# A change to a kernel

A Trainium2 kernel in raw Bass. Each change is traced through the code before it is run; then its result is given, and at the end why.

## The inputs

From the reference program:

~~~python
kernel_name = 'mk_sandwich_d1_jaxref_r8_07be8e'
~~~

The reference program's inputs, by name, type and shape:

~~~text
L0_attn_hidden_states: float32 [8, 512, 128]
L0_attn_Wq: float32 [256, 128]
L0_attn_Wk: float32 [256, 128]
L0_attn_Wv: float32 [1024, 128]
L0_attn_Wo: float32 [128, 1024]
L0_attn_g_weight: float32 [64]
L0_ffn_Wqkv: float32 [6, 128, 3072]
L0_ffn_q_scale: float32 [6, 64]
L0_ffn_k_scale: float32 [6, 64]
L0_ffn_Wo: float32 [6, 1024, 128]
L0_ffn_ln_g: float32 [6, 128]
L0_ffn_ln_b: float32 [6, 128]
L0_ffn_W1: float32 [6, 128, 682]
L0_ffn_b1: float32 [6, 682]
L0_ffn_W2: float32 [6, 341, 128]
L0_ffn_b2: float32 [6, 128]
~~~

## The kernel

This version passes the check below. Parts that the changes do not touch are left out, as marked.

~~~python
from contextlib import ExitStack
import numpy as np
import concourse.bass as bass
from concourse import mybir
F32 = mybir.dt.float32
F32R = mybir.dt.float32r
BF16 = mybir.dt.bfloat16
ACT = mybir.ActivationFunctionType
ALU = mybir.AluOpType
AX_X = mybir.AxisListType.X
NB, L, D = 8, 512, 128
DEPTH = 6
F1 = 341
# ... lines 14 to 24 stand in the diff
def constants():
    c = np.zeros((128, CONST_COLS), np.float32)
    def part(n):
        o, w = CONST[n]
        return c[:, o:o + w]
    eye = np.eye(128, dtype=np.float32)
    part("ident")[:] = eye
    part("cm")[:] = eye - np.float32(1.0 / 128)
    part("om")[:] = 1.0 / 128
# ... lines 34 to 41 stand in the diff
                part("hsel")[64 * s:64 * s + 64, 32 * k + base + 2 * k + s] = 1.0
    for j in range(3):
        for i in range(4):
# ... lines 45 to 51 stand in the diff
    for i in range(8):
# ... lines 53 to 62 stand in the diff
    freqs = (t[:, None] * inv_freq[None, :]).astype(np.float32)
    base = ((half + 0.4 * 64) / (1.4 * 64)).astype(np.float64)
    power = (np.arange(L) - L // 2) / 16.0
    scale = base[None, :] ** power[:, None]
    cos, sin = np.cos(freqs.astype(np.float64)), np.sin(freqs.astype(np.float64))
    sgn = np.where(np.arange(64) < 32, 1.0, -1.0)
    def dims(a):
        return np.concatenate([a, a], 1)
# ... lines 71 to 83 stand in the diff
    def __init__(self, eng):
        self.eng, self.used, self.sem, self.val = eng, False, None, 0
class Queues:
# ... lines 87 to 89 left out
    def op(self, eng, fn, *after, sem=None):
        tok = Tok(eng)
# ... lines 92 to 97 left out
        self.q[eng].append((fn, flat, tok, sem, self.phase))
        return tok
    def number(self, new_sem):
        sems, counts = {}, {}
        for eng, ops in self.q.items():
            for fn, after, tok, sem, phase in ops:
                if sem is None and not tok.used:
                    continue
                key = sem if sem is not None else (eng, phase)
                if key not in sems:
                    sems[key] = new_sem("s_" + "_".join(str(x) for x in (key if isinstance(key, tuple) else (key,))))
                    counts[key] = 0
                counts[key] += 16 if sem is not None else 1
                tok.sem, tok.val = sems[key], counts[key]
                tok.key = key
    def emit(self, eng, e):
        seen = {}
        for fn, after, tok, sem, phase in self.q[eng]:
# ... lines 116 to 122 left out
            if tok.sem is not None:
                ins.then_inc(tok.sem, 16 if sem is not None else 1)
class Slot:
    def __init__(self, buf, ring=None):
        self.buf, self.ring, self.after, self.n = buf, ring, [], 0
# ... lines 128 to 132 left out
        self.after = toks
# ... lines 134 to 136 left out
class Ring:
    def __init__(self, bufs):
        self.idle = []
        for n, b in enumerate(bufs):
            s = Slot(b, self.idle)
            s.n = n
            self.idle.append(s)
    def take(self):
        assert self.idle, "every buffer is in use"
        s = self.idle.pop(0)
        return s, s.after
def i_activation(*a, **k):
    return lambda e: e.activation(*a, **k)
def i_copy(*a, **k):
    return lambda e: e.copy(*a, **k)
def i_memset(*a, **k):
    return lambda e: e.memset(*a, **k)
# ... lines 154 to 157 left out
def i_tensor_copy(*a, **k):
    return lambda e: e.tensor_copy(*a, **k)
def i_tensor_reduce(*a, **k):
    return lambda e: e.tensor_reduce(*a, **k)
def i_tensor_scalar(*a, **k):
    return lambda e: e.tensor_scalar(*a, **k)
def i_tensor_tensor(*a, **k):
    return lambda e: e.tensor_tensor(*a, **k)
def i_transpose(*a, **k):
    return lambda e: e.transpose(*a, **k)
def mm(o, lhsT, rhs, start=True, stop=True, **kw):
    return lambda e: e.matmul(o, lhsT, rhs, start=start, stop=stop, **kw)
def run(*gens):
    gens = list(gens)
    while gens:
        for g in list(gens):
            if not steps(g):
                gens.remove(g)
# ... lines 176 to 180 left out
def steps(g, n=1):
    for _ in range(n):
        try:
            next(g)
        except StopIteration:
            return False
    return True
def build(nc, xin, cst, awq, awk, awv, awo, wqkv, wo, w1, w2, vec, out):
    with ExitStack() as ctx:
        def sb(name, shape, dt=F32, c=ctx):
# ... lines 191 to 197 stand in the diff
        WO = sb("WO", [128, 8, 128])
        W1H = sb("W1H", [128, 2 * F1], F32R)
# ... lines 200 to 230 stand in the diff
        q = Queues()
        op = q.op
        def pe(fn, *a):
            return op("pe", fn, *a)
        def act(fn, *a):
            return op("act", fn, *a)
        def dve(fn, *a):
            return op("dve", fn, *a)
        def pool(fn, *a):
            return op("pool", fn, *a)
        def dma(o, i, key, *a):
            return op("sp", lambda e: e.dma_start(o, i), *a, sem=key)
        def split(eng, hi, lo, src, *a):
            t1 = act(i_copy(hi, src), *a)
            t2 = eng(i_tensor_tensor(lo, src, hi.bitcast(F32), ALU.subtract), t1)
            return [t1, t2]
        def mm3(o, lh, ll, rh, rl, *a):
            pe(mm(o, lh, rh, True, False), *a)
            pe(mm(o, lh, rl, False, False), *a)
            return pe(mm(o, ll, rh, False, True), *a)
        t_c = dma(C[:, :], cst[:, 0:KEPT], "c")
        t_v = dma(VEC[:, :, :], vec, "v")
        n_sel = CONST_COLS - KEPT
        t_s = dma(Vf[:, 0:n_sel], cst[:, KEPT:CONST_COLS], "c2")
        t_aq = dma(Vf[:, 2304:2560], awq, "w0")
# ... lines 256 to 280 stand in the diff
            v, r, u, w = (nt[:, i, 0:n] for i in range(4))
            t = act(i_activation(u, v, ACT.Ln), *a)
            t = act(i_activation(r, u, ACT.Exp, scale=-0.5), t)
            t = dve(i_tensor_tensor(u, v, r, ALU.mult), t)
            t = dve(i_scalar_tensor_tensor(u, u, -0.5, r, ALU.mult, ALU.mult), t)
            return dve(i_scalar_tensor_tensor(w, u, 1.5, r, ALU.add, ALU.mult), t)
# ... lines 287 to 291 left out
        def variance(dst, src, *a, keep=None):
            g, f = G.take()
            p = pe(mm(g.buf[:, :], cmt, src), *a, f, t_c)
            sq, f = Qr.take()
            t_sq = act(i_activation(sq.buf[:, :], g.buf[:, :], ACT.Square), p, f)
            g.free = [t_sq]
            if keep is not None:
                g.after += keep_copy(keep, g)
            yield
            g2, f = G.take()
            for k in range(4):
                p = pe(mm(g2.buf[:, k:k + 1], sq.buf[:, 128 * k:128 * k + 128], cn("om")), t_sq, f)
            sq.free = [p]
            t = dve(i_tensor_scalar(dst, g2.buf[:, 0:4], EPS, None, ALU.add), p, *a)
            g2.free = [t]
            yield
            return t
# ... lines 309 to 311 left out
        def norm(src, *a):
            nt, f1 = Nr.take()
            xc, f2 = Tr.take()
            keep = {"xc": xc, "f": f2}
            t = yield from variance(nt.buf[:, 0, 0:4], src, *a, f1, keep=keep)
            t = rsqrt(nt.buf, 4, t)
            yield
# ... lines 319 to 327 stand in the diff
            h, f = Tr.take()
            t1 = act(i_copy(h.buf[:, :].bitcast(F32R), w.buf[:, :]), t, f)
            r, f = Rr.take()
            t2 = dve(i_scalar_tensor_tensor(r.buf[:, :], h.buf[:, :], cn("hilo")[:, 2:3], w.buf[:, :], ALU.mult, ALU.add), t1, f)
# ... lines 332 to 334 left out
        def inverse_roots(slot, op0, s0, op1, s1, p, between=None):
            v, f = Tr.take()
            t = dve(i_tensor_scalar(v.buf[:, :], slot.buf[:, :], s0, s1, op0, op1) if op1 is not None else
                    i_tensor_scalar(v.buf[:, :], slot.buf[:, :], s0, None, op0), p, f)
            slot.free = [t]
            u, f = Tr.take()
            t = act(i_activation(u.buf[:, :], v.buf[:, :], ACT.Ln), t, f)
            r, f = Tr.take()
            t = act(i_activation(r.buf[:, :], u.buf[:, :], ACT.Exp, scale=-0.5), t, f)
            yield
            if between:
                between()
            t = dve(i_tensor_tensor(u.buf[:, :], v.buf[:, :], r.buf[:, :], ALU.mult), t)
            v.free = [t]
            t = dve(i_scalar_tensor_tensor(u.buf[:, :], u.buf[:, :], -0.5, r.buf[:, :], ALU.mult, ALU.mult), t)
            t = dve(i_scalar_tensor_tensor(r.buf[:, :], u.buf[:, :], 1.5, r.buf[:, :], ALU.add, ALU.mult), t)
            u.free = [t]
            yield
            return two_parts(r, t)
        def inverses(slot, p):
# ... lines 355 to 360 left out
            slot.free = [t]
            t = dve(i_scalar_tensor_tensor(r.buf[:, :], u.buf[:, :], 2.0, r.buf[:, :], ALU.add, ALU.mult), t)
# ... lines 363 to 365 left out
        def pair_rows(r, i, *a):
            g, f = G.take()
            return g, pe(mm(g.buf[:, :], bselr[:, 128 * i:128 * i + 128], r.buf[:, :]), c2, *a, f)
# ... lines 369 to 375 stand in the diff
            t_x = dma(s0.buf[:, :].rearrange("p (a d) -> p a d", a=4), xin[b].rearrange("(a p) d -> p a d", p=128),
                      f"x{b % 2}", f)
            g, f = G.take()
            for i in range(4):
                p = pe(i_transpose(g.buf[:, 128 * i:128 * i + 128], s0.buf[:, 128 * i:128 * i + 128], ident), t_x, t_c, f)
            xa, f = Tr.take()
            s0.free = [p]
            t_xa = act(i_copy(xa.buf[:, :], g.buf[:, :]), p, f)
            g.free = [t_xa]
            xa_of[b] = (xa, t_xa)
            yield
            xc, gr, t = yield from norm(xa.buf[:, :], t_xa)
# ... lines 388 to 400 stand in the diff
                    c = slice(1024 * n + 128 * hp, 1024 * n + 128 * hp + 128)
                    g, f = G.take()
                    p = mm3(g.buf[:, :], WH[:, c], WL[:, c], xh, xl, t_xs, t_wa, f)
                    h, f = Tr.take()
                    t = act(i_copy(h.buf[:, :].bitcast(F32R), g.buf[:, :]), p, f)
                    t = dve(i_scalar_tensor_tensor(dst[:, hp, :], h.buf[:, :], cn("hilo")[:, n:n + 1], g.buf[:, :],
                                                   ALU.mult, ALU.add), t, sa["k"][hp])
                    g.free = [t]
                    h.free = [t]
                    toks.append(t)
                    yield
# ... lines 412 to 418 stand in the diff
                    c = slice(2048 + 512 * n, 2560 + 512 * n)
                    k = slice(128 * i, 128 * i + 128)
                    g, f = G.take()
                    p = mm3(g.buf[:, :], xh[:, k], xl[:, k], WH[:, c], WL[:, c], t_xs, t_wa, f)
                    t = act(i_copy(V[:, i, 512 * n:512 * n + 512], g.buf[:, :]), p, sa["v"])
                    g.free = [t]
                    toks.append(t)
# ... lines 426 to 432 left out
            t = dve(i_tensor_copy(cumt[:, :], g.buf[:, 0:32]), p, sa["cum"])
# ... lines 434 to 436 left out
        def a_attend(b):
            t_v_ready, t_cum = v_of[b]
            t_y, ss = [], []
            f_ss = ssb.free
            for hp in range(8):
                f_y = yb.free
                for j in range(4):
                    pts = []
                    n = L - 128 * j
                    for s in range(2):
                        st, f = S.take()
                        r0 = 64 * s
                        p = pe(mm(st.buf[:, 0:n], KA[r0:r0 + 64, hp, 128 * j:128 * j + 128], QA[r0:r0 + 64, hp, 128 * j:512]),
                               qa_ready[(b, hp)], f)
                        pt, f = Pr.take()
                        t = act(i_activation(pt.buf[:, 0:n], st.buf[:, 0:n], ACT.Square, bias=1.0, scale=0.25), p, f)
                        st.free = [t]
                        t2 = dve(i_scalar_tensor_tensor(pt.buf[:, 0:128], pt.buf[:, 0:128], 1.0, cn("tri"),
                                                        ALU.add, ALU.mult), t)
# ... lines 456 to 459 left out
                    for s in range(2):
                        h = 2 * hp + s
                        pt, tt = pts[s]
                        p2 = pe(mm(yb.buf[64 * s:64 * s + 64, 128 * j:512], V[:, j, 64 * h:64 * h + 64], pt.buf[:, 0:n],
                                   j == 0, j == 3), tt, t_v_ready, f_y)
                    for s in range(2):
                        pts[s][0].free = [p2]
                cb = cumt[:, 4 * hp:4 * hp + 4].rearrange("p (a o) -> p a o", o=1).broadcast_to([128, 4, 128])
                d = dve(i_tensor_tensor(AO[:, hp, :].rearrange("p (a c) -> p a c", a=4),
                                        yb.buf[:, :].rearrange("p (a c) -> p a c", a=4), cb, ALU.add), p2, t_cum, sa["ao"])
                yb.free = [d]
                sq, f = Qr.take()
                a = act(i_activation(sq.buf[:, :], AO[:, hp, :], ACT.Square), d, f)
                ss.append((sq, a))
# ... lines 474 to 480 stand in the diff
                if hp == 3:
                    yield True
            sa["v"] = p2
            sa["cum"] = t_y[-1]
            r, t = yield from inverse_roots(ssb, ALU.mult, 1.0 / 64, ALU.add, 4 * EPS, p)
# ... lines 486 to 496 left out
        def a_out(b):
# ... lines 498 to 506 left out
            xc, gr, t = yield from norm(z.buf[:, :], t_z)
            m = dve(i_tensor_tensor(z.buf[:, :], xc.buf[:, :], gr.buf[:, :], ALU.mult), t)
            xc.free = [m]
            gr.free = [m]
            t_x1 = pool(i_tensor_tensor(xa.buf[:, :], xa.buf[:, :], z.buf[:, :], ALU.add), m, t_xa)
            x1_store[b] = dma(x1d[:, b, :], xa.buf[:, :], f"x1s{b}", t_x1)
            z.free = [t_x1]
# ... lines 514 to 521 stand in the diff
            yield
        def a_next(b):
            yield from a_load(b)
            yield from a_qk(b, 0)
        run(a_next(0))
        run(a_v(0))
        for b in range(NB):
            att = a_attend(b)
            gens = []
            if b:
                gens = [a_out(b - 1)]
                steps(gens[0], 1)
            run(until(att), a_qk(b, 1), *gens)
            run(att, *([a_next(b + 1)] if b + 1 < NB else []))
            if b + 1 < NB:
                run(a_v(b + 1))
# ... lines 538 to 544 stand in the diff
            t = dma(Vf[:, 0:3072], wqkv[layer], "w4", stage_free)
            t_w["1d"] = dma(Vf[:, 3072:3072 + 2 * F1], w1[layer], "w6", stage_free)
            toks = []
            for c in range(0, 3072, 512):
                toks += split(dve, WH[:, c:c + 512], WL[:, c:c + 512], Vf[:, c:c + 512], t, wh_done)
# ... lines 550 to 560 left out
        for layer in range(DEPTH):
            q.phase += 1
            v_ready, qk_ready, wq_reads = {}, {}, []
            t_wq = t_w["qkv"]
            if layer:
                act(lambda e: e.preload_act_table_set("natural_log_exp_and_others"))
            st["v"] = [t_w["1"] + t_wq] * 2
# ... lines 568 to 606 stand in the diff
                    return p
                for i in range(4):
                    hp = 4 * hf + i
# ... lines 610 to 653 stand in the diff
                    if i == 3:
                        r.free = [p]
                    yield
# ... lines 657 to 680 stand in the diff
                ep = pool(i_tensor_tensor(
                    er.buf[:, :].rearrange("p (a c) -> p a c", a=16),
                    mt.buf[0:32, 32:64].rearrange("p (o c) -> p o c", o=1).broadcast_to([32, 16, 32]),
# ... lines 684 to 718 stand in the diff
                yield
# ... lines 720 to 726 stand in the diff
                    if i == 3:
                        r.free = [p]
                    yield
                g, f = G.take()
# ... lines 731 to 737 stand in the diff
                wo_done[:] = [p]
# ... lines 739 to 790 stand in the diff
                g, p = spread(VAR[:, 3, 4 * b:4 * b + 4], t_r)
                var_reads.append(p)
                t = dve(i_tensor_tensor(xc.buf[:, :], xc.buf[:, :], g.buf[:, :], ALU.mult), t, p)
                g.free = [t]
# ... lines 795 to 803 stand in the diff
                    ga, f = G.take()
                    pa = mm3(ga.buf[0:n, :], W1H[:, o:o + n], W1L[:, o:o + n], xh, xl, t_xs, t_w["1"], f)
                    gg, f = G.take()
                    o += F1
                    pg = mm3(gg.buf[0:n, :], W1H[:, o:o + n], W1L[:, o:o + n], xh, xl, f)
                    h, f = Tr.take()
                    a = act(i_activation(h.buf[0:n, :], gg.buf[0:n, :], ACT.Gelu, bias=VEC[0:n, layer, 5 + i:6 + i]), pg, f)
# ... lines 811 to 814 left out
                    hs.append((h, d))
                    yield
                xs.free = [pg]
                w1_reads.append(pg)
                g, f = S.take()
                for i, (o, n) in enumerate(FP):
# ... lines 821 to 827 stand in the diff
                x_ready[b] = [d1, d2]
                w2_reads.append(p)
# ... lines 830 to 835 left out
            gens = [ffn(b) for b in range(NB)]
# ... lines 837 to 847 left out
            if more:
                run(loader)
                w12_done = [w1_reads[-1], w2_reads[-1]]
                finish_w1(layer + 1)
            st["var"] = var_reads
        q.phase += 1
        outs = []
# ... lines 855 to 862 stand in the diff
            xc, gr, t = yield from norm(u.buf[:, :], [a1, a2])
            m = dve(i_tensor_tensor(xc.buf[:, :], xc.buf[:, :], gr.buf[:, :], ALU.mult), t)
            gr.free = [m]
            m = pool(i_tensor_tensor(r.buf[:, :], r.buf[:, :], xc.buf[:, :], ALU.add), m, t_r)
            xc.free = [m]
# ... lines 868 to 884 left out
        def _(e):
            q.emit("sp", e)
        @block.tensor
        def _(e):
            q.emit("pe", e)
        @block.vector
        def _(e):
            q.emit("dve", e)
        @block.scalar
        def _(e):
            q.emit("act", e)
        @block.gpsimd
        def _(e):
            q.emit("pool", e)
def kernel(**inputs):
# ... lines 900 to 926 left out
    for name, a in data:
        a = _np.ascontiguousarray(a)
        arrays["in_" + name] = a
        args.append(nc.dram_tensor("in_" + name, a.shape, _mybir.dt.from_np(a.dtype), kind="ExternalInput").ap())
# ... lines 931 to 934 left out
~~~

## The check

Each version is built for the chip and then run in the instruction-level simulator with its race detector on. The run must end, and the outputs must be finite and agree with the reference within bounds. A version can fail by a data race, a semaphore race, a deadlock, NaN or inf, wrong values, a read of memory that it has not written, or a refusal by the build. The simulator fills memory that was never written with NaN and refuses most reads of bytes that still belong to an earlier tile.

## Change 1, to the kernel above

~~~diff
--- before.py
+++ after.py
@@ -14,11 +14,10 @@
 FP = [(0, 114), (114, 114), (228, 113)]
 EPS = 1e-5
 NEG = -1.0e30
-QB = [(96 * t, min(96, L - 96 * t)) for t in range(6)]
 CONST = {}
 CONST_COLS = 0
-for _n, _w in (("ident", 128), ("cm", 128), ("om", 1), ("one", 1), ("tri", 128), ("hsel", 64), ("osel", 64), ("cum", 12),
-               ("mske", 16), ("hilo", 3), ("tab", 2048), ("nsel", 256), ("bsel", 1536), ("mask", 512)):
+for _n, _w in (("ident", 128), ("cm", 128), ("om", 1), ("one", 1), ("tri", 128), ("hsel", 64), ("ssel", 64), ("cum", 12),
+               ("mske", 16), ("hilo", 3), ("tab", 2048), ("nsel", 256), ("bsel", 1024), ("mask", 480), ("kneg", 288)):
     CONST[_n] = (CONST_COLS, _w)
     CONST_COLS += _w
 KEPT = CONST["nsel"][0]
@@ -34,8 +33,8 @@
     r = np.arange(128)
     part("one")[:] = 1.0
     part("tri")[:] = r[:, None] <= r[None, :]
-    part("osel")[:, 0:32] = np.arange(32) % 16 != 1
-    part("osel")[:, 32:64] = np.arange(32) % 16 == 1
+    for i in range(2):
+        part("ssel")[:, 32 * i:32 * i + 32] = (r[:, None] // 64 + i) % 2 == np.arange(32)[None, :] % 2
     for k in range(2):
         for base in (0, 16):
             for s in range(2):
@@ -45,7 +44,11 @@
             part("cum")[:, 4 * j + i] = float(i > j)
     for p in range(32):
         part("mske")[p, p % 16] = 1.0
-        part("nsel")[p, 128 * (p // 16):128 * (p // 16) + 128] = -1.0
+        for i in range(2):
+            o = 128 * i + 64 * ((p // 16 + p % 16 // 2 + i) % 2)
+            part("nsel")[p, o:o + 64] = -1.0
+            part("kneg")[i, p] = (p // 16 + p % 16 // 2) % 2 == i
+        part("kneg")[2, p] = p % 2
     part("hilo")[:, 0] = -1.0 * (r % 64 // 16 == 1)
     part("hilo")[:, 1] = -1.0 * (r % 64 // 16 == 2)
     part("hilo")[:, 2] = -1.0 * (r % 32 >= 16)
@@ -53,10 +56,6 @@
         for s in range(2):
             for base in (0, 16):
                 part("bsel")[32 * (i % 4) + 2 * (i // 4) + s + base, 128 * i + 64 * s:128 * i + 64 * s + 64] = 1.0
-    for h in range(8):
-        for base in (0, 16):
-            o = 1024 + 64 * h
-            part("bsel")[32 * (h % 4) + h // 4 + base, o:o + 64] = 1.0
     half = np.arange(0, 64, 2, dtype=np.float32)
     inv_freq = (1.0 / np.float32(10000.0) ** (half / np.float32(64))).astype(np.float32)
     t = np.arange(L, dtype=np.float32)
@@ -71,13 +70,12 @@
     tabs = [dims(cos * scale) * 8.0, dims(sin * scale) * sgn * 8.0, dims(cos / scale), dims(sin / scale) * sgn]
     for i, a in enumerate(tabs):
         part("tab")[:, 512 * i:512 * i + 512] = np.concatenate([a.T, a.T], 0)
-    m = np.full((128, L), NEG, np.float32)
-    for ti, (q0, nq) in enumerate(QB):
-        for q in range(q0, q0 + nq):
-            for rr in range(128):
-                j = q0 - 32 + rr
-                if 0 <= j < L and 0 <= q - j <= 32:
-                    m[rr, q] = 0.0
+    d = np.arange(96)[None, :] - (r % 64)[:, None]
+    m = np.tile(np.where((d >= 0) & (d <= 32), 0.0, NEG), (1, 5))
+    for i in range(2):
+        part("kneg")[i, 32 + 64 * (1 - i):96 + 64 * (1 - i)] = NEG
+        part("kneg")[i, 160 + 64 * i:224 + 64 * i] = NEG
+    part("kneg")[2, 160:288] = NEG
     part("mask")[:] = m
     return c
 class Tok:
@@ -191,7 +189,7 @@
             return c.enter_context(nc.sbuf_tensor(name, shape, dt))
         x1d = nc.dram_tensor("x1_scratch", (128, NB, L), F32, kind="Internal").ap()
         bank = [ctx.enter_context(nc.psum_tensor(f"bank{i}", [128, 512], F32)) for i in range(8)]
-        X = sb("X", [128, NB, L + 33])
+        X = sb("X", [128, NB, L + 1])
         C = sb("C", [128, KEPT])
         WH = sb("WH", [128, 3072], F32R)
         WL = sb("WL", [128, 3072], F32R)
@@ -200,31 +198,37 @@
         W1L = sb("W1L", [128, 2 * F1], F32R)
         W2 = sb("W2", [128, 3, 128])
         VEC = sb("VEC", [128, DEPTH, 16])
-        V = sb("V", [128, 6, 1024])
+        VB = sb("VB", [128, 9, 512])
         AO = sb("AO", [128, 8, L])
         nselr = sb("nselr", [32, 256], F32R)
-        bselr = sb("bselr", [128, 1536], F32R)
+        bselr = sb("bselr", [128, 1024], F32R)
         identb = sb("identb", [128, 128], BF16)
-        maskb = sb("maskb", [128, L], BF16)
+        zb = sb("zb", [1, L], BF16)
+        maskb = sb("maskb", [128, 480], BF16)
+        knegb = sb("knegb", [3, 288], BF16)
         cumt = sb("cumt", [128, 32])
         VAR = sb("VAR", [128, 4, 32])
-        Tr = Ring([sb(f"T{i}", [128, L]) for i in range(11)])
+        Tr = Ring([sb(f"T{i}", [128, L]) for i in range(14)])
         Qr = Ring([sb(f"sq{i}", [128, L]) for i in range(5)])
         Rr = Ring([sb(f"R{i}", [128, L], F32R) for i in range(2)])
-        Xr = Ring([(sb(f"XH{i}", [128, L + 33], F32R), sb(f"XL{i}", [128, L + 33], F32R)) for i in range(2)])
+        Xr = Ring([(sb(f"XH{i}", [128, L + 64], F32R), sb(f"XL{i}", [128, L + 64], F32R)) for i in range(2)])
         Er = Ring([sb(f"E{i}", [32, L], F32R) for i in range(2)])
-        Pr = Ring([sb(f"P{i}", [128, L]) for i in range(6)])
-        Mr = Ring([sb(f"M{i}", [128, 64]) for i in range(3)])
+        Pr = Ring([sb(f"P{i}", [128, 736]) for i in range(5)])
+        Mt = [sb(f"M{i}", [128, 96]) for i in range(3)]
+        Mr = Ring(Mt)
         Nr = Ring([sb(f"N{i}", [128, 4, 4]) for i in range(3)])
         with ExitStack() as ca:
             QA = sb("QA", [128, 8, L], F32R, ca)
             KA = sb("KA", [128, 8, L], F32R, ca)
         Q = sb("Q", [128, 8, L])
-        K = sb("K", [128, 8, L + 32])
+        K = sb("K", [128, 8, L])
         G = Ring(bank[0:2])
         S = Ring(bank[2:5])
         yb, ssb, smb = Slot(bank[5]), Slot(bank[6]), Slot(bank[7])
-        Vf = V[:, :, :].rearrange("p a b -> p (a b)")
+        Vf = VB[:, :, :].rearrange("p a b -> p (a b)")
+        V = Vf[:, 0:4096].rearrange("p (a b) -> p a b", a=4)
+        Vj = VB[:, :, :].rearrange("p j (h d) -> p j h d", d=64)
+        AOf = AO[:, :, :].rearrange("p a b -> p (a b)")
         def cn(n, rows=128):
             o, w = CONST[n]
             return C[0:rows, o:o + w]
@@ -256,25 +260,29 @@
         t_ak = dma(Vf[:, 2560:2816], awk, "w1")
         t_av = dma(Vf[:, 2816:3840], awv, "w2")
         t_ao = dma(WO[:, :, :], awo.rearrange("p (c d) -> p c d", c=8), "w3")
-        z0 = pool(i_memset(X[:, :, 0:33], 0.0))
-        z2 = pool(i_memset(Vf[:, 3840:5888], 0.0))
+        z1 = [pool(i_memset(m[:, 0:1], NEG)) for m in Mt]
+        z2b = [pool(i_memset(z[:, 0:64].bitcast(F32), 0.0)) for x in Xr.idle for z in x.buf]
+        z3 = pool(i_memset(zb[:, :], 0.0))
+        z0 = pool(i_memset(X[:, :, 0:1], 0.0))
+        z2 = pool(i_memset(AOf[:, 0:2048], 0.0))
         act(lambda e: e.preload_act_table_set("natural_log_exp_and_others"))
         c1 = dve(i_tensor_copy(nselr[:, :], Vf[0:32, 0:256]), t_s)
-        c2 = dve(i_tensor_copy(bselr[:, :], Vf[:, 256:1792]), t_s)
-        c4 = dve(i_tensor_copy(maskb[:, :], Vf[:, 1792:2304]), t_s)
+        c2 = dve(i_tensor_copy(bselr[:, :], Vf[:, 256:1280]), t_s)
+        c4 = dve(i_tensor_copy(maskb[:, :], Vf[:, 1280:1760]), t_s)
+        c5 = dve(i_tensor_copy(knegb[:, :], Vf[0:3, 1760:2048]), t_s)
         c3 = dve(i_tensor_copy(identb[:, :], cn("ident")), t_c)
         t_wa = []
         for n, tw in ((0, t_aq), (1, t_ak)):
-            dst = Vf[:, 3840 + 1024 * n:4864 + 1024 * n].rearrange("p (h c) -> p h c", c=64)
+            dst = AOf[:, 1024 * n:1024 + 1024 * n].rearrange("p (h c) -> p h c", c=64)
             src = Vf[:, 2304 + 256 * n:2560 + 256 * n].rearrange("p (h c) -> p h c", c=16)
             cp = [pool(i_tensor_copy(dst[:, :, 16 * i:16 * i + 16], src), tw, z2) for i in range(3)]
             for i in range(2):
-                a, b = 1024 * n + 512 * i, 3840 + 1024 * n + 512 * i
-                t_wa += split(dve, WH[:, a:a + 512], WL[:, a:a + 512], Vf[:, b:b + 512], cp)
+                a = 1024 * n + 512 * i
+                t_wa += split(dve, WH[:, a:a + 512], WL[:, a:a + 512], AOf[:, a:a + 512], cp)
         for i in range(2):
             t_wa += split(dve, WH[:, 2048 + 512 * i:2560 + 512 * i], WL[:, 2048 + 512 * i:2560 + 512 * i],
                           Vf[:, 2816 + 512 * i:3328 + 512 * i], t_av)
-        stage_read = [c1, c2, c4] + t_wa
+        stage_read = [c1, c2, c4, c5] + t_wa
         ident = cn("ident")
         cmt = cn("cm")
         def rsqrt(nt, n, *a):
@@ -319,9 +327,9 @@
             gr, p = spread(nt.buf[:, 3, 0:4], t)
             nt.free = [p]
             return xc, gr, [keep["t"], p]
-        def row_sums(slot, tiles, kind, k, *a):
+        def row_sums(slot, tiles, k, *a):
             for c, (t, tok) in enumerate(tiles):
-                p = pe(mm(slot.buf[32 * c:32 * c + 32, :], cn(kind)[:, 32 * k:32 * k + 32], t.buf[:, :], k == 0, k == 1),
+                p = pe(mm(slot.buf[32 * c:32 * c + 32, :], cn("hsel")[:, 32 * k:32 * k + 32], t.buf[:, :], k == 0, k == 1),
                        [x[1] for x in tiles], *a, t_c)
             return p
         def two_parts(w, t):
@@ -369,7 +377,7 @@
         x_ready = [None] * NB
         x1_store = [None] * NB
         xa_of, xs_of, v_of = {}, {}, {}
-        sa = {"v": stage_read, "ao": None, "cum": None, "k": [None] * 8}
+        sa = {"v": stage_read, "ao": t_wa, "cum": None, "k": [None] * 8}
         qa_ready = {}
         def a_load(b):
             s0, f = Tr.take()
@@ -388,13 +396,13 @@
             t_xn = dve(i_tensor_tensor(xc.buf[:, :], xc.buf[:, :], gr.buf[:, :], ALU.mult), t)
             gr.free = [t_xn]
             xs, f = Xr.take()
-            t = split(pool, xs.buf[0][:, 0:L], xs.buf[1][:, 0:L], xc.buf[:, :], t_xn, f)
+            t = split(pool, xs.buf[0][:, 64:], xs.buf[1][:, 64:], xc.buf[:, :], t_xn, f)
             xc.free = t
             xs_of[b] = (xs, t)
             yield
         def a_qk(b, hf):
             xs, t_xs = xs_of[b]
-            xh, xl = (z[:, 0:L] for z in xs.buf)
+            xh, xl = (z[:, 64:] for z in xs.buf)
             for hp in range(4 * hf, 4 * hf + 4):
                 toks = []
                 for n, dst in ((0, QA), (1, KA)):
@@ -412,7 +420,7 @@
                 qa_ready[(b, hp)] = toks
         def a_v(b):
             xs, t_xs = xs_of[b]
-            xh, xl = xs.buf
+            xh, xl = (z[:, 64:] for z in xs.buf)
             toks = []
             for i in range(4):
                 for n in range(2):
@@ -474,7 +482,7 @@
                 t_y.append(d)
                 yield
                 if hp % 4 == 3:
-                    p = row_sums(ssb, ss, "hsel", hp // 4, f_ss)
+                    p = row_sums(ssb, ss, hp // 4, f_ss)
                     for sq, _ in ss:
                         sq.free = [p]
                     ss = []
@@ -514,8 +522,8 @@
             yield
             xc, gr, t = yield from norm(xa.buf[:, :], t_x1)
             xa.free = [x1_store[b], t[1]]
-            m1 = dve(i_tensor_tensor(X[0:64, b, 32:32 + L], xc.buf[0:64, :], gr.buf[0:64, :], ALU.mult), t, z0)
-            m2 = dve(i_tensor_tensor(X[64:128, b, 33:33 + L], xc.buf[64:128, :], gr.buf[64:128, :], ALU.mult), t, z0)
+            m1 = dve(i_tensor_tensor(X[0:64, b, 0:L], xc.buf[0:64, :], gr.buf[0:64, :], ALU.mult), t, z0)
+            m2 = dve(i_tensor_tensor(X[64:128, b, 1:1 + L], xc.buf[64:128, :], gr.buf[64:128, :], ALU.mult), t, z0)
             xc.free = [m1, m2]
             gr.free = [m1, m2]
             x_ready[b] = [m1, m2]
@@ -538,7 +546,11 @@
         run(a_out(NB - 1))
         end_a = sa["v"]
         wh_done = [v_of[NB - 1][1], sa["v"]]
-        z1 = pool(i_memset(K[:, :, 0:32], 0.0), end_a)
+        def phase_slots():
+            out, S.idle[:] = sorted(S.idle, key=lambda x: x.n), []
+            return out
+        def end_slots(slots):
+            S.idle.extend(slots)
         st = {"k": [end_a] * 8, "ao": [sa["wo"]] * 2}
         wo_done, w12_done = [sa["wo"]], []
         def load_split(layer, stage_free):
@@ -568,39 +580,46 @@
             tb = CONST["tab"][0]
             def xsplit(b):
                 xs, f = Xr.take()
-                t = split(pool, xs.buf[0][:, 0:L + 32], xs.buf[1][:, 0:L + 32], X[:, b, 0:L + 32], x_ready[b], f)
+                t = split(pool, xs.buf[0][:, 64:], xs.buf[1][:, 64:], X[:, b, 0:L], x_ready[b], f)
                 xs_of[b] = (xs, t)
             def vproj(b, hf):
                 xs, t_xs = xs_of[b]
                 xh, xl = xs.buf
-                w = slice(2048 + 512 * hf, 2560 + 512 * hf)
+                wh, wl = (w[:, 2048 + 512 * hf:2560 + 512 * hf].rearrange("p (i s d) -> p s i d", i=4, s=2) for w in (WH, WL))
                 toks = []
-                for t in range(6):
-                    n = 128 if t < 5 else 64
-                    k = slice(96 * t, 96 * t + n)
+                for c in range(5):
                     g, f = G.take()
-                    p = mm3(g.buf[0:n, :], xh[:, k], xl[:, k], WH[:, w], WL[:, w], t_wq, t_xs, f)
-                    a = act(i_copy(V[0:n, t, 512 * hf:512 * hf + 512], g.buf[0:n, :]), p, st["v"][hf])
+                    m = 128 if c < 4 else 64
+                    for s in ((0, 1) if c < 4 else (1,)):
+                        k = slice(128 * c + 64 - 64 * s, 128 * c + 64 - 64 * s + m)
+                        o = 256 * s if c < 4 else 0
+                        p = mm3(g.buf[0:m, o:o + 256], xh[:, k], xl[:, k], wh[:, s], wl[:, s], t_wq, t_xs, z2b, f)
+                    n = 2 if c < 4 else 1
+                    a = act(i_copy(Vj[0:m, 2 * c:2 * c + n, 4 * hf:4 * hf + 4, :],
+                                   g.buf[0:m, 0:256 * n].rearrange("p (a h d) -> p a h d", a=n, d=64)), p, st["v"][hf])
                     g.free = [a]
                     toks.append(a)
-                    if t == 5:
+                    if c == 4:
                         v_ready[(b, hf)] = toks
                         wq_reads.append(p)
                         if hf == 1:
                             xs.free = [p]
-                    yield
-            def proj(b, hf):
+                    if c != 3:
+                        yield
+            def add(pr, least=1):
+                if len(pr["adds"]) < least:
+                    return
+                dst, t1, t3, d1, tok, hp = pr["adds"].pop(0)
+                r = pool(i_tensor_tensor(dst, t1.buf[:, :], t3.buf[:, :], ALU.add), d1, tok, st["k"][hp])
+                t1.free = [r]
+                t3.free = [r]
+                pr["raw"].append(r)
+            def proj(b, hf, pr):
                 xs, t_xs = xs_of[b]
-                xh, xl = (z[:, 32:32 + L] for z in xs.buf)
-                raw, ss, adds = [], [], []
-                def add():
-                    dst, t1, t3, d1, tok, hp = adds.pop(0)
-                    r = pool(i_tensor_tensor(dst, t1.buf[:, :], t3.buf[:, :], ALU.add), d1, tok, st["k"][hp])
-                    t1.free = [r]
-                    t3.free = [r]
-                    raw.append(r)
+                xh, xl = (z[:, 64:] for z in xs.buf)
+                ss = []
                 def sums(k):
-                    p = row_sums(ssb, ss[0:4], "hsel", k, f_ss)
+                    p = row_sums(ssb, ss[0:4], k, f_ss)
                     for x, _ in ss[0:4]:
                         x.free = [p]
                     del ss[0:4]
@@ -610,44 +629,43 @@
                     for w in range(2):
                         c = slice(1024 * w + 128 * hp, 1024 * w + 128 * hp + 128)
                         g, f = G.take()
-                        p = mm3(g.buf[:, :], WH[:, c], WL[:, c], xh, xl, t_wq, t_xs, f)
+                        p = mm3(g.buf[:, :], WH[:, c], WL[:, c], xh[:, :], xl[:, :], t_wq, t_xs, f)
                         t1, f = Tr.take()
                         a = act(i_copy(t1.buf[:, :], g.buf[:, :]), p, f)
                         g.free = [a]
                         sq, f = Qr.take()
-                        a = act(i_activation(sq.buf[:, :], t1.buf[:, :], ACT.Square), a, f)
-                        ss.append((sq, a))
+                        a2 = act(i_activation(sq.buf[:, :], t1.buf[:, :], ACT.Square), a, f)
+                        ss.append((sq, a2))
                         scl = VEC[:, layer, 9 + w:10 + w]
                         o = tb + 1024 * w
                         t2, f = Tr.take()
                         d2 = dve(i_scalar_tensor_tensor(t2.buf[:, :], t1.buf[:, :], scl, C[:, o + 512:o + 1024],
                                                         ALU.mult, ALU.mult), a, t_c, t_v, f)
                         d1 = dve(i_scalar_tensor_tensor(t1.buf[:, :], t1.buf[:, :], scl, C[:, o:o + 512],
-                                                        ALU.mult, ALU.mult))
+                                                        ALU.mult, ALU.mult), a2)
                         t3, f = Tr.take()
                         for x in range(4):
                             y = x ^ 1
                             tok = dma(t3.buf[32 * x:32 * x + 32, :], t2.buf[32 * y:32 * y + 32, :], f"t{t3.n}", d2, f)
                         t2.free = [tok]
-                        adds.append((Q[:, hp, :] if w == 0 else K[:, hp, 32:32 + L], t1, t3, d1, tok, hp))
-                        if len(adds) > 2:
-                            add()
+                        pr["adds"].append((Q[:, hp, :] if w == 0 else K[:, hp, :], t1, t3, d1, tok, hp))
                         if i == 2 and w == 0:
                             f_ss = ssb.free
                             sums(0)
                         yield
                 wq_reads.append(p)
                 p = sums(1)
-                add()
-                r, t = yield from inverse_roots(ssb, ALU.max, 1e-24, None, None, p, between=add)
+                r, t = yield from inverse_roots(ssb, ALU.max, 1e-24, None, None, p)
                 yield
                 for i in range(4):
                     hp = 4 * hf + i
                     fin = []
+                    while len(pr["raw"]) < 2 * i + 2:
+                        add(pr)
                     for w in range(2):
                         g, p = pair_rows(r, 2 * i + w, t)
-                        dst = Q[:, hp, :] if w == 0 else K[:, hp, 32:32 + L]
-                        d = dve(i_tensor_tensor(dst, dst, g.buf[:, :], ALU.mult), p, raw[2 * i + w])
+                        dst = Q[:, hp, :] if w == 0 else K[:, hp, :]
+                        d = dve(i_tensor_tensor(dst, dst, g.buf[:, :], ALU.mult), p, pr["raw"][2 * i + w])
                         g.free = [d]
                         fin.append(d)
                     qk_ready[(b, hp)] = fin
@@ -657,24 +675,33 @@
             def attend(b, hp, sums):
                 hf = hp // 4
                 mt, f = Mr.take()
-                sk = []
-                for s in range(2):
-                    k, f2 = S.take()
-                    pe(mm(k.buf[:, :], identb[:, :], maskb[:, :], True, False, skip_group_check=True), c3, c4, f2)
-                    sk.append(k)
-                    for t, (q0, nq) in enumerate(QB):
-                        m = 128 if t < 5 else 64
-                        p = pe(mm(sk[s].buf[0:m, q0:q0 + nq], K[64 * s:64 * s + 64, hp, 96 * t:96 * t + m],
-                                  Q[64 * s:64 * s + 64, hp, q0:q0 + nq], False, False, skip_group_check=True),
-                               qk_ready[(b, hp)], z1)
-                    d = dve(i_tensor_reduce(mt.buf[:, 16 * s:16 * s + 16],
-                                            sk[s].buf[:, :].rearrange("p (a c) -> p a c", c=32),
-                                            AX_X, ALU.max, apply_transpose=True), p, f)
+                sa_, sb_ = SB[hp % 2], SB[2]
+                parts = [(sa_, 0, 5, 480), (sb_, 5, 8, 256)]
+                d = []
+                for k, j0, j1, n in parts:
+                    pe(mm(k.buf[:, 0:n], identb[:, :], maskb[:, 0:n], True, False, skip_group_check=True), c3, c4, k.after)
+                    for j in range(j0, j1):
+                        o, nq = 96 * (j - j0), min(96, L - 64 * j)
+                        for s in range(2):
+                            r0, r1 = 64 * s, 64 * ((s + j) % 2)
+                            p = pe(mm(k.buf[r1:r1 + 64, o:o + nq], K[r0:r0 + 64, hp, 64 * j:64 * j + 64],
+                                      Q[r0:r0 + 64, hp, 64 * j:64 * j + nq], False, False, skip_group_check=True),
+                                   qk_ready[(b, hp)])
+                    c = 1 + 3 * j0
+                    d = dve(i_tensor_reduce(mt.buf[:, c:c + n // 32], k.buf[:, 0:n].rearrange("p (a c) -> p a c", c=32),
+                                            AX_X, ALU.max, apply_transpose=True), p, f, z1)
                 st["k"][hp] = p
+                own = mt.buf[:, 1:25].rearrange("p (r j u) -> p r j u", r=1, u=3)[:, :, :, 0:2].broadcast_to([128, 2, 8, 2])
+                also = mt.buf[:, 0:24].rearrange("p (r j u) -> p r j u", r=1, u=3)[:, :, :, 0:1].broadcast_to([128, 2, 8, 2])
+                d = [dve(i_tensor_copy(mt.buf[:, o:o + 32].rearrange("p (r j u) -> p r j u", r=2, u=2), x), d)
+                     for o, x in ((32, own), (64, also))]
                 yield
                 g, f = G.take()
-                p = pe(i_transpose(g.buf[0:32, 0:128], mt.buf[:, 0:32], ident), d, f)
-                d = dve(i_tensor_reduce(mt.buf[0:32, 32:64], g.buf[0:32, 0:128].rearrange("p (k c) -> p c k", k=4),
+                for i in range(2):
+                    o = 128 * i
+                    pe(mm(g.buf[0:32, o:o + 128], knegb[:, 0:32], knegb[:, 32 + o:160 + o], True, False), c5, f)
+                    p = pe(mm(g.buf[0:32, o:o + 128], mt.buf[:, 32 + 32 * i:64 + 32 * i], ident, False, True), d)
+                d = dve(i_tensor_reduce(mt.buf[0:32, 32:64], g.buf[0:32, 0:256].rearrange("p (k c) -> p c k", k=8),
                                         AX_X, ALU.max), p)
                 g.free = [d]
                 er, f = Er.take()
@@ -684,35 +711,61 @@
                     cn("mske", 32).rearrange("p (a o) -> p a o", o=1).broadcast_to([32, 16, 32]), ALU.mult), d, f)
                 mt.free = [ep]
                 yield
-                pts = []
-                for s in range(2):
-                    p = pe(mm(sk[s].buf[:, :], nselr[:, 128 * s:128 * s + 128], er.buf[:, :], False, True,
-                              skip_group_check=True), ep, c1)
-                    pt, f = Pr.take()
-                    a = act(i_activation(pt.buf[:, :], sk[s].buf[:, :], ACT.Exp), p, f)
-                    sk[s].free = [a]
-                    pts.append((pt, a))
+                ej = er.buf[:, :].rearrange("p (j c) -> p j c", c=64)
+                pt, f = Pr.take()
+                done = []
+                for k, j0, j1, n in reversed(parts):
+                    whole = j1 - j0 if j1 < 8 else j1 - j0 - 1
+                    main = j1 - j0 if j1 < 8 else 2
+                    kj = k.buf[:, 0:480].rearrange("p (j c) -> p j c", c=96)
+                    pe(mm(kj[:, 0:main, 0:64], nselr[:, 0:128], ej[:, j0:j0 + main, :], False, False, skip_group_check=True),
+                       ep, c1)
+                    if main < j1 - j0:
+                        pe(mm(k.buf[:, 192:256], nselr[:, 0:128], ej[:, 7, :], False, False, skip_group_check=True))
+                    p = pe(mm(kj[:, 0:whole, 64:96], nselr[:, 128:256], ej[:, j0 + 1:j0 + 1 + whole, 0:32], False, True,
+                              skip_group_check=True))
+                    a = act(i_activation(pt.buf[:, 96 * j0:96 * j0 + n], k.buf[:, 0:n], ACT.Exp), p, f)
+                    k.after = [a]
+                    done.append(a)
                 er.free = [p]
                 yield
                 f_y = yb.free
-                for t, (q0, nq) in enumerate(QB):
-                    m = 128 if t < 5 else 64
+                pe(mm(yb.buf[:, :], zb[:, 0:128], zb[:, :], True, False, skip_group_check=True), f_y, z3)
+                for j in range(8):
+                    nq = min(96, L - 64 * j)
                     for s in range(2):
-                        h = 2 * hp + s
-                        p = pe(mm(yb.buf[64 * s:64 * s + 64, q0:q0 + nq], V[0:m, t, 64 * h:64 * h + 64],
-                                  pts[s][0].buf[0:m, q0:q0 + nq]), pts[0][1], pts[1][1], v_ready[(b, hf)], f_y)
+                        r0, r1 = 64 * s, 64 * ((s + j) % 2)
+                        c = 2 * (j // 2) if s == 0 else min(2 * ((j + 1) // 2) + 1, 8)
+                        p = pe(mm(yb.buf[r0:r0 + 64, 64 * j:64 * j + nq], Vj[r1:r1 + 64, c, hp, :],
+                                  pt.buf[r1:r1 + 64, 96 * j:96 * j + nq], False, j == 7, skip_group_check=True),
+                               done, v_ready[(b, hf)])
                 st["v"][hf] = p
                 t_y = act(i_copy(AO[:, hp, :], yb.buf[:, :]), p, st["ao"][hf])
                 yb.free = [t_y]
-                sums["pt"] += pts
+                sums["pt"].append(pt)
                 sums["y"].append(t_y)
-                if hp % 2:
-                    if hp % 4 == 1:
-                        sums["f"] = smb.free
-                    p = row_sums(smb, sums["pt"], "osel", hp % 4 // 2, sums["f"])
-                    for pt, _ in sums["pt"]:
+                if hp % 4 == 3:
+                    f = smb.free
+                    for i, corner in ((0, 0), (1, 0), (0, 1), (1, 1)):
+                        for c, pt in enumerate(sums["pt"]):
+                            o = smb.buf[32 * c:32 * c + 32, :].rearrange("p (j c) -> p j c", c=32)
+                            sel = cn("ssel")[:, 32 * i:32 * i + 32]
+                            if corner:
+                                n = 4 - i
+                                q0 = 2 + 2 * i
+                                x = pt.buf[:, 0:672].rearrange("p (j c) -> p j c", c=96)[:, i:7:2, 64:96]
+                                y = o[:, q0:q0 + 4 * (n - 1) + 1:4, :]
+                            elif i == 0:
+                                x = pt.buf[:, 0:672].rearrange("p (j c) -> p j c", c=96)[:, 0:7:2, 0:64]
+                                y = smb.buf[32 * c:32 * c + 32, :].rearrange("p (j c) -> p j c", c=64)[:, 0:8:2, :]
+                            else:
+                                x = pt.buf[:, 96:736].rearrange("p (j c) -> p j c", c=64)
+                                y = smb.buf[32 * c:32 * c + 32, :].rearrange("p (j c) -> p j c", c=64)[:, 1:8:2, :]
+                                x = x[:, 0:10:3, :]
+                            p = pe(mm(y, sel, x, corner == 0, corner == 1, skip_group_check=True), f, done)
+                    for pt in sums["pt"]:
                         pt.free = [p]
-                    sums["pt"], sums["p"] = [], p
+                    sums["p"] = p
                 yield
             def scale_out(b, hf, sums):
                 r, t = yield from inverses(smb, sums["p"])
@@ -720,7 +773,7 @@
                 ready = []
                 for i in range(4):
                     hp = 4 * hf + i
-                    g, p = pair_rows(r, 8 + i, t)
+                    g, p = pair_rows(r, i, t)
                     d = dve(i_tensor_tensor(AO[:, hp, :], AO[:, hp, :], g.buf[:, :], ALU.mult), p, sums["y"][i])
                     g.free = [d]
                     ready.append(d)
@@ -731,7 +784,7 @@
                 for i in range(4):
                     p = pe(mm(g.buf[:, :], WO[:, 4 * hf + i, :], AO[:, 4 * hf + i, :], i == 0, i == 3), ready[i], t_w["o"], f)
                 st["ao"][hf] = p
-                x0, x1 = X[0:64, b, 32:32 + L], X[64:128, b, 33:33 + L]
+                x0, x1 = X[0:64, b, 0:L], X[64:128, b, 1:1 + L]
                 d1 = dve(i_tensor_tensor(x0, g.buf[0:64, :], x0, ALU.add), p, xs_of[b][1])
                 d2 = dve(i_tensor_tensor(x1, g.buf[64:128, :], x1, ALU.add), p, xs_of[b][1])
                 g.free = [d1, d2]
@@ -739,52 +792,64 @@
                 yield
                 if hf == 1:
                     x_ready[b] = [d1, d2]
-                    t = yield from variance(VAR[:, 0, 4 * b:4 * b + 4], X[:, b, 32:32 + L], [d1, d2], var_free)
+                    t = yield from variance(VAR[:, 0, 4 * b:4 * b + 4], X[:, b, 0:L], [d1, d2], var_free)
                     var_ready.append(t)
             var_ready, var_free = [], st.get("var")
             halves = [(b, hf) for b in range(NB) for hf in range(2)]
-            between = ["po", "p", "po", "p", "po", "po", "po", "po", "xpo", "vpv", "voo", "vp", "vp", "vp", "pp", "pp"]
-            tail = None
+            between = ["pv", "amp", "apo",
+                       "po", "ampv", "apo",
+                       "po", "ampo", "apov",
+                       "vop", "aaopx", "opo"]
+            tail, rest = None, None
             before = None
+            SB = phase_slots()
             xsplit(0)
-            run(proj(0, 0), vproj(0, 0))
+            pr = {"adds": [], "raw": []}
+            now = proj(0, 0, pr)
+            vp = vproj(0, 0)
+            for _ in range(8):
+                steps(now)
+                steps(vp)
+                add(pr, 3)
+            steps(now, 4)
             for n, (b, hf) in enumerate(halves):
                 nxt = halves[n + 1] if n + 1 < len(halves) else None
-                gens = {"o": tail, "p": proj(*nxt) if nxt else None, "v": vproj(*nxt) if nxt else None}
+                pr = {"adds": [], "raw": []}
+                gens = {"o": tail, "m": now, "p": proj(*nxt, pr) if nxt else None, "v": vproj(*nxt) if nxt else None}
                 sums = {"pt": [], "y": []}
-                at = 0
-                def fill():
-                    nonlocal at
-                    for c in between[at]:
+                def fill(what):
+                    for c in what:
                         if c == "x":
                             if hf == 0 and b + 1 < NB:
                                 xsplit(b + 1)
+                        elif c == "a":
+                            add(pr, 2)
                         elif gens[c]:
                             steps(gens[c])
-                    at += 1
                 for i in range(4):
                     g = attend(b, 4 * hf + i, sums)
                     steps(g)
+                    fill(between[3 * i])
+                    steps(g)
                     if before:
                         steps(before, 2)
-                    fill()
-                    fill()
+                    fill(between[3 * i + 1])
                     steps(g)
-                    fill()
-                    steps(g)
-                    fill()
+                    fill(between[3 * i + 2])
                     before = g
-                run(*[g for g in gens.values() if g])
+                run(*[gens[c] for c in "ov" if gens[c]])
+                now = gens["p"]
                 tail = scale_out(b, hf, sums)
             steps(before, 2)
             run(tail)
+            end_slots(SB)
             wh_done = wq_reads[-2:]
             q.phase += 1
             t_r = rsqrt(VAR, 32, var_ready)
             var_reads = []
             def ffn(b):
                 g, f = G.take()
-                p = pe(mm(g.buf[:, :], cmt, X[:, b, 32:32 + L]), x_ready[b], f)
+                p = pe(mm(g.buf[:, :], cmt, X[:, b, 0:L]), x_ready[b], f)
                 xc, f = Tr.take()
                 t = act(i_copy(xc.buf[:, :], g.buf[:, :]), p, f)
                 g.free = [t]
@@ -795,9 +860,9 @@
                 t = dve(i_tensor_scalar(xc.buf[:, :], xc.buf[:, :], VEC[:, layer, 0:1], VEC[:, layer, 1:2],
                                         ALU.mult, ALU.add), t, t_v)
                 xs, f = Xr.take()
-                t_xs = split(pool, xs.buf[0][:, 0:L], xs.buf[1][:, 0:L], xc.buf[:, :], t, f)
+                t_xs = split(pool, xs.buf[0][:, 64:], xs.buf[1][:, 64:], xc.buf[:, :], t, f)
                 xc.free = t_xs
-                xh, xl = (z[:, 0:L] for z in xs.buf)
+                xh, xl = (z[:, 64:] for z in xs.buf)
                 yield
                 hs = []
                 for i, (o, n) in enumerate(FP):
@@ -821,7 +886,7 @@
                     p = pe(mm(g.buf[:, :], W2[0:n, i, :], hs[i][0].buf[0:n, :], i == 0, i == 2), hs[i][1], t_w["2"], f)
                 for h, _ in hs:
                     h.free = [p]
-                x0, x1 = X[0:64, b, 32:32 + L], X[64:128, b, 33:33 + L]
+                x0, x1 = X[0:64, b, 0:L], X[64:128, b, 1:1 + L]
                 d1 = dve(i_scalar_tensor_tensor(x0, g.buf[0:64, :], VEC[0:64, layer, 8:9], x0, ALU.add, ALU.add), p)
                 d2 = dve(i_scalar_tensor_tensor(x1, g.buf[64:128, :], VEC[64:128, layer, 8:9], x1, ALU.add, ALU.add), p)
                 g.free = [d1, d2]
@@ -855,8 +920,8 @@
         act(lambda e: e.preload_act_table_set("natural_log_exp_and_others"))
         def final(b):
             u, f = Tr.take()
-            a1 = act(i_copy(u.buf[0:64, :], X[0:64, b, 32:32 + L]), x_ready[b], f)
-            a2 = act(i_copy(u.buf[64:128, :], X[64:128, b, 33:33 + L]), x_ready[b])
+            a1 = act(i_copy(u.buf[0:64, :], X[0:64, b, 0:L]), x_ready[b], f)
+            a2 = act(i_copy(u.buf[64:128, :], X[64:128, b, 1:1 + L]), x_ready[b])
             r, f = Tr.take()
             t_r = dma(r.buf[:, :], x1d[:, b, :], f"x{b % 2}", x1_store[b], f)
             yield
~~~

### Trace

**Step 1. The hunks, in order.**
- Constants: `QB` goes. `osel` becomes `ssel`, `bsel` shrinks to 1024 columns, `mask` to 480, and `kneg` (288) is new.
- `X` becomes [128,8,513]. `V` becomes a view of `VB` [128,9,512], with `Vj` as its nine head-blocked slots.
- `zb` and `knegb` are new. Tr has 14 buffers, Xr buffers are 576 wide, Pr has 5 of 736 columns, M tiles have 96, and `K` loses its padding.
- Prologue: staging of awq/awk moves into `AOf`, with memsets `z1`, `z2b`, `z3`.
- Phase A reads `xs` at 64 and up.
- `phase_slots` takes the three S banks out of the ring as `SB`.
- `vproj` fills nine slots, and `proj` moves its adds into `pr`.
- `attend` uses `SB[hp % 2]` and `SB[2]`, one P tile, and `Vj`.
- `between` and the interleave loop are rewritten. FFN and final change their X columns.

**Step 2. Staging.** From nsel onward there are 256+1024+480+288 = 2048 columns. The copies read 0:256, 256:1280, 1280:1760 and 1760:2048, all inside the DMA `t_s`. awq starts at 2304 and awv ends at 3840, under 4608. `w4` and `w6` reach 3754. `AOf[:, 0:2048]` is zeroed by `z2` before the pool copies, and the first AO write waits on `sa["ao"]`, now `t_wa`, which holds both halves of each split. Staging is sound.

**Step 3. Space.** Per partition, in bytes: X 16416, C 10372, WH+WL 24576, WO 4096, W1H+W1L 5456, W2 1536, VEC 384, VB 18432, AO 16384, nselr 1024, bselr 4096, identb 256, zb 1024, maskb 960, knegb 576, cumt 128, VAR 512, Tr 28672, Qr 10240, Rr 4096, Xr 9216, Er 4096, Pr 14720, M 1152, N 192, Q+K 32768 (QA and KA are scoped by `ca`). The sum is 211380. The Trainium skill's SBUF page gives 224 KiB less 16 KiB, which is about 208 KiB. That leaves about 1,400 bytes, more than the small rounding of a few tensors.

**Step 4. Is the V layout consistent?** For s=0, slot 2c takes xs columns 128c+64 on, that is tokens 128c to 128c+127. For s=1, slot 2c+1 takes tokens 128c-64 on. The first 64 of c=0 come from the columns zeroed by `z2b`, which is among the waits. With c=4, m=64, slot 8 holds tokens 448 to 511. The reader at j=0, s=1 uses rows 64:128 of slot 1, tokens 0..63. At j=1, s=1 it uses rows 0:64 of slot 3, tokens 64..127. At j=7, s=1, min(9,8)=8 with rows 0:64 gives tokens 448..511. Addresses agree.

**Step 5. Are Q and K ready when `attend` starts?** `proj` needs 8 steps for its loop, 3 for the sums and roots, and a twelfth for head i=0. The prologue gives 8+4. `between` contains twelve `p`, and its `m` in entries 1, 4 and 7 produces heads 1, 2 and 3 before they start. The `while len(pr["raw"])` loop always has adds to pop, as eight were appended. No stall here.

**Step 6. Is SB[2] safe when every head shares it?** Scores wait on `k.after`. The third step of the former head has already set `k.after = [a]` before the next head is created. Its exp is therefore ordered before the new mask matmul. P tiles: four are held per half and released in the last head's fourth step, which precedes the third step of the next half's first head. Five buffers are enough.

**Step 7. Does `vproj` of the next half overwrite V while a head still needs it?** An `attend` generator yields after scores, after `ep`, after exp, and after PV. The inner loop gives a head three steps and then sets `before = g`. Thus head i=3 of a half leaves that half with its PV matmuls unissued, and `run(*[gens[c] for c in "ov" if gens[c]])` does not run `before`.

The new order in the next half at i=0 is: `steps(g)`, `fill(between[0])`, `steps(g)`, and only then `steps(before, 2)`. `between[0]` is `"pv"`, so one `v` step comes before the pending PV. The removed code stepped `before` ahead of the first `fill`.

With numbers, n=0 is (0,0), whose last head is hp=3. During it, `x` in `"aaopx"` ran `xsplit(1)`, so `xs_of[1]` exists. At n=1, (0,1), nxt is (1,0) and `gens["v"]` is `vproj(1,0)`. The first fill issues its c=0 work, ending in the ACT copy into `Vj[0:128, 0:2, 0:4, :]`, waiting on `p, st["v"][0]`. At that moment `st["v"][0]` is the PV token of hp=2, since `st["v"][hf] = p` for hp=3 is executed only in its fourth step. Afterwards `steps(before, 2)` appends hp=3's PV, which reads `Vj[r1:r1 + 64, c, 3, :]` with c=0 for j=0 and c=1 for j=0, s=1. Those are exactly the bytes rewritten with batch 1's values, while the head belongs to batch 0.

**Step 8. Might another edge order the pair?** The PV waits on `done` (exps queued on ACT before the copy), on old `v_ready[(0,0)]`, on `f_y` and on `z3`. None names the new copy. Between them on PE stands g's second step, whose G slot alternates: proj took one bank, vproj the other, so the transpose step takes the one freed by proj's copy, which is earlier on ACT than the V copy. Its `d` comes from DVE copies of `mt`. The V copy waits only on its own mm3 and on hp=2's PV, both ahead of hp=3's PV in PE order. Neither direction is ordered: ACT write against PE read of the same SBUF bytes. Even if the copy always landed first, head 3 would read the wrong batch's V. The hazard recurs in each later half with a next one.

**Step 9. Row tiles in one bank.** Scores at j=0, s=1 use K rows 64:128 into partitions 64:128 of the bank; j=1, s=0 uses rows 0:64 into the same partitions. PV has the same pattern in `yb`. The PSUM page warns that different row tiles writing one bank × quadrant collide, and nothing here separates the two instructions. Previously each s had its own bank. Whether the simulator flags it is not visible, but it falls in the same class.

**Step 10. Remaining places.** X columns 0:L and 1:1+L match in phase A, FFN and final, with column 0 zeroed by `z0`. `end_slots` returns the slots with their `after` lists before the FFN takes S. `d1` now waits on `a2`, covering the in-place write of `t1`.

**Step 11. Weighing.** The unordered overwrite of V slots 0 and 1 ahead of the deferred PV is built into the queues from the second half of layer 0. The race detector should meet it before output values are compared. The row-tile collision points to the same kind of failure. Forecast: a data race, with wrong values behind it.

Verdict before the run: it fails with a data race (chance of passing: 5 in 100).

### Result

The version failed with a data race.

~~~text
PsumBankConflict: PSUM bank conflict (core 0): PE WRITE(bank2) and the earlier PE WRITE(bank2) both use PSUM bank 2, partitions 64-95, and nothing orders them: the earlier instruction is PE instruction #2296 and engine PE is only synchronized with PE instructions through #2293. PSUM collision: two Tensor Engine matmuls from different row tiles (stationary operands at SBUF partitions 64 and 0, tiling mode 64x64) write the same PSUM bank quadrant (partitions 64-127 and 64-127) without ordering. The PE array runs different row tiles of one tiling mode concurrently; on trn2 this is NRT error 1004 (PSUM_COLLISION) at 4 or more fp32 columns per matmul and silently wrong sums at 1-2 columns.
Prior Instruction I-8313 :  PE Matmult out=[dt.float32@bank2_set+32768:[[512, 64], [1, 96]]] in=[dt.float32@Q_set+262144:[[4096, 64], [1, 96]], dt.float32@K_set+262144:[[4096, 64], [1, 64]]] start_tensor_calc=False stop_tensor_calc=False tile_size=(64, 64) tile_position=(64, 64) 
Current Instruction I-8314 :  PE Matmult out=[dt.float32@bank2_set+32864:[[512, 64], [1, 96]]] in=[dt.float32@Q_set+64:[[4096, 64], [1, 96]], dt.float32@K_set+64:[[4096, 64], [1, 64]]] start_tensor_calc=False stop_tensor_calc=False tile_size=(64, 64) tile_position=(0, 64) 
~~~

## Trying a fix

Step 9: I-8313 (j=0, s=1, K rows 64) and I-8314 (j=1, s=0, rows 0) share bank2 partitions 64-127. Wait once between even and odd j; likewise in `yb`. Step 7's `v` must follow `before`. In `smb`, the second `start` clears the even columns' bits.

~~~diff
--- before.py
+++ after.py
@@ -681,5 +681,8 @@
                 for k, j0, j1, n in parts:
                     pe(mm(k.buf[:, 0:n], identb[:, :], maskb[:, 0:n], True, False, skip_group_check=True), c3, c4, k.after)
-                    for j in range(j0, j1):
+                    turn = None
+                    for j in sorted(range(j0, j1), key=lambda x: x % 2):
+                        if j % 2 and turn is None:
+                            turn = p
                         o, nq = 96 * (j - j0), min(96, L - 64 * j)
                         for s in range(2):
@@ -687,5 +690,5 @@
                             p = pe(mm(k.buf[r1:r1 + 64, o:o + nq], K[r0:r0 + 64, hp, 64 * j:64 * j + 64],
                                       Q[r0:r0 + 64, hp, 64 * j:64 * j + nq], False, False, skip_group_check=True),
-                                   qk_ready[(b, hp)])
+                                   qk_ready[(b, hp)], turn)
                     c = 1 + 3 * j0
                     d = dve(i_tensor_reduce(mt.buf[:, c:c + n // 32], k.buf[:, 0:n].rearrange("p (a c) -> p a c", c=32),
@@ -732,5 +735,8 @@
                 f_y = yb.free
                 pe(mm(yb.buf[:, :], zb[:, 0:128], zb[:, :], True, False, skip_group_check=True), f_y, z3)
-                for j in range(8):
+                turn = None
+                for j in sorted(range(8), key=lambda x: x % 2):
+                    if j % 2 and turn is None:
+                        turn = p
                     nq = min(96, L - 64 * j)
                     for s in range(2):
@@ -739,5 +745,5 @@
                         p = pe(mm(yb.buf[r0:r0 + 64, 64 * j:64 * j + nq], Vj[r1:r1 + 64, c, hp, :],
                                   pt.buf[r1:r1 + 64, 96 * j:96 * j + nq], False, j == 7, skip_group_check=True),
-                               done, v_ready[(b, hf)])
+                               done, v_ready[(b, hf)], turn)
                 st["v"][hf] = p
                 t_y = act(i_copy(AO[:, hp, :], yb.buf[:, :]), p, st["ao"][hf])
@@ -747,4 +753,5 @@
                 if hp % 4 == 3:
                     f = smb.free
+                    pe(mm(smb.buf[:, :], zb[:, 0:128], zb[:, :], True, False, skip_group_check=True), f, z3)
                     for i, corner in ((0, 0), (1, 0), (0, 1), (1, 1)):
                         for c, pt in enumerate(sums["pt"]):
@@ -763,5 +770,5 @@
                                 y = smb.buf[32 * c:32 * c + 32, :].rearrange("p (j c) -> p j c", c=64)[:, 1:8:2, :]
                                 x = x[:, 0:10:3, :]
-                            p = pe(mm(y, sel, x, corner == 0, corner == 1, skip_group_check=True), f, done)
+                            p = pe(mm(y, sel, x, False, corner == 1, skip_group_check=True), f, done)
                     for pt in sums["pt"]:
                         pt.free = [p]
@@ -797,5 +804,5 @@
             var_ready, var_free = [], st.get("var")
             halves = [(b, hf) for b in range(NB) for hf in range(2)]
-            between = ["pv", "amp", "apo",
+            between = ["p", "ampv", "apo",
                        "po", "ampv", "apo",
                        "po", "ampo", "apov",
~~~

Even blocks keep each row tile on its own half; the odd blocks start after the last even matmul has completed. `v` then sees the deferred PV's token, and `smb` accumulates on a zeroed bank. No SBUF is added, and each head adds three PE tokens. The main risk is that the left-out lines of `op` or `emit` drop a wait of PE on its own token; a fault hidden so far is the other. Chance of passing: 66 in 100.

The patched version passed the check.

The run confirms that the patch cures the fault and that PE's wait on its own token is kept; the patched version was not run on a chip. Within a bank the odd blocks no longer overlap the even ones, and the first `v` step comes later. The added `zb` matmul in `smb` is more than a single first start would need. No run tested the `between` or `smb` hunk alone, so neither is proven.

## Why change 1 failed

The rule is in the message and in the Trainium skill's PSUM page: different row tiles may not write one bank × quadrant at once, and software must order them. Before the change each s had its own bank through `sk`, so only one row tile wrote scores there. In the old PV loop both s read V from partition 0.

A chip would be harmed too: the message reports error 1004 at four or more fp32 columns, and these matmuls have 96.

The trace in hindsight. The forecast was right, and step 9 reached the reported cause: "nothing here separates the two instructions". Step 11 names the right kind of failure but weighs the two faults the wrong way: it leads with the overwrite from "the second half of layer 0", yet the collision stands in the first head's scores. The result settles step 9's doubt about the simulator. Step 9's "Previously each s had its own bank" is true of the scores alone: the old PV loop wrote both `s` into `yb`.

Step 7's V overwrite holds on the printed code, but the failing run stopped before it. The patched version lacks it: `steps(before, 2)` precedes the first `v`, now in `"ampv"`.

The trace missed the `smb` sums, which the failing run did not reach either. The start at i=1, corner 0 clears the quadrant's bits, so i=1, corner 1 overwrites the first 32 columns of the 64-column blocks 2, 4 and 6 instead of adding to them. In the patched version only the `zb` matmul starts that bank.

To carry over. When matmuls with operands of 64 rows or fewer are moved to share a PSUM bank, list each one's operand start partition and output quadrants. Writes from different row tiles of one tiling mode to one bank × quadrant must be ordered, as by a semaphore wait, even at disjoint columns.
